# A change to a kernel

A Trainium2 kernel in raw Bass. Each change is traced through the code before it is run; then its result is given, and at the end why.

## The inputs

From the reference program:

~~~python
kernel_name = 'mk_gnn_preln_d2_gnn_r8_3482e6'
~~~

The reference program's inputs, by name, type and shape:

~~~text
x: float32 [6250, 512]
src: int32 [100000]
dst: int32 [100000]
edge_attr_4: float32 [100000, 4]
edge_attr_8: float32 [100000, 8]
L0_gnn_Wk: float32 [512, 256]
L0_gnn_bk: float32 [256]
L0_gnn_Wq: float32 [512, 256]
L0_gnn_bq: float32 [256]
L0_gnn_Wv: float32 [512, 256]
L0_gnn_bv: float32 [256]
L0_gnn_Wa: float32 [256, 512]
L0_gnn_ba: float32 [512]
L0_gnn_Wf: float32 [512, 512]
L0_gnn_bf: float32 [512]
L1_gnn_W_up0: float32 [128, 128]
L1_gnn_W_up1: float32 [128, 128]
L1_gnn_W_mlp1: float32 [8, 64]
L1_gnn_W_mlp2: float32 [64, 64]
L1_gnn_W_mlp3: float32 [64, 64]
L1_gnn_W_mlp4: float32 [64, 512]
L1_gnn_W_out0: float32 [256, 128]
L1_gnn_W_out1: float32 [256, 128]
~~~

## The kernel

This version passes the check below. Parts that the changes do not touch are left out, as marked.

~~~python
from contextlib import ExitStack
import concourse.bass as bass
from concourse import mybir
ALU = mybir.AluOpType
ACT = mybir.ActivationFunctionType
AX = mybir.AxisListType
F32 = mybir.dt.float32
F32R = mybir.dt.float32r
BF16 = mybir.dt.bfloat16
I32 = mybir.dt.int32
P = 128
D = 512
# ... lines 13 to 15 left out
MUL = 128
HID = 64
RB = 8
MW = 8 * MUL
U = 4
# ... lines 21 to 25 left out
SILU_2MOM = 1.679177
# ... lines 27 to 31 left out
def after(eng, sem, value):
    if not isinstance(value, int) or value > 0:
        eng.wait_ge(sem, value)
def held(eng, passed):
    eng.sem_inc(passed, 1)
def software_pipeline(eng, tiles, unroll, stages):
    rounds = tiles // unroll
    assert rounds > -(-max(lag for lag, _ in stages) // unroll)
    start = 1 + -(-max(lag for lag, _ in stages) // unroll)
    for t in range(start * unroll):
        for lag, stage in stages:
            if t >= lag:
                stage((t - lag) // unroll, (t - lag) % unroll)
    with eng.Fori(start, rounds) as i:
        for j in range(unroll):
            for lag, stage in stages:
                back = (j - lag) // unroll
                stage(i + back if back else i, (j - lag) % unroll)
    for t in range(rounds * unroll, tiles + max(lag for lag, _ in stages)):
        for lag, stage in stages:
            if t - lag < tiles:
                stage((t - lag) // unroll, (t - lag) % unroll)
def straight_pipeline(count, stages):
    for step in range(count + max(lag for lag, _ in stages)):
        for lag, stage in stages:
            if 0 <= step - lag < count:
                stage(step - lag)
# ... lines 59 to 64 left out
class Space:
    def __init__(self, nc, ctx, prefix):
        self.nc, self.ctx, self.prefix = nc, ctx, prefix
    def sb(self, name, shape, dt=F32):
        return self.ctx.enter_context(self.nc.sbuf_tensor(self.prefix + name, shape, dt))
    def ps(self, name, shape):
        return self.ctx.enter_context(self.nc.psum_tensor(self.prefix + name, shape, F32))
    def sem(self, name):
        return self.ctx.enter_context(self.nc.semaphore(self.prefix + name))
    def cleared_sem(self, name):
        return self.nc.alloc_semaphore(name=self.prefix + name)
def build_setup(nc, w, dram, n_rows, groups):
    half_groups = groups // 2
    with ExitStack() as ctx:
# ... lines 79 to 92 left out
        spans = s.sb("spans", [1, groups * U], I32)
# ... lines 94 to 105 left out
        def _(sync):
# ... lines 107 to 127 left out
            sync.dma_start(w["base"][:, :], dram["base"].to_broadcast([P, groups])).then_inc(base_in, 16)
            sync.dma_start(w["start"][:, :], dram["start"].to_broadcast([P, groups * U])).then_inc(base_in, 16)
# ... lines 130 to 132 left out
        def _(act):
# ... lines 134 to 138 left out
            for half in range(2):
                lo, hi = half * HID, (half + 1) * HID
                act.dma_start(mlp4[lo:hi, :], dram["L1_gnn_W_mlp4"]).then_inc(loaded, 16)
                act.dma_start(w["mlp1"][half * RB:(half + 1) * RB, lo:hi], dram["L1_gnn_W_mlp1"]).then_inc(loaded, 16)
                act.dma_start(w["mlp2"][lo:hi, lo:hi], dram["L1_gnn_W_mlp2"]).then_inc(loaded, 16)
                for copy in range(2):
                    act.dma_start(w["mlp3"][lo:hi, half, copy * HID:(copy + 1) * HID], dram["L1_gnn_W_mlp3"]).then_inc(loaded, 16)
            act.wait_ge(loaded, 16 * N_LOADED)
        @block.gpsimd
        def _(pool):
            pool.memset(w["mlp1"][:, :], 0.0).then_inc(cleared, 1)
            pool.memset(w["mlp2"][:, :], 0.0).then_inc(cleared, 1)
            pool.memset(w["mlp3"][:, :, :], 0.0).then_inc(cleared, 1)
# ... lines 152 to 162 left out
        def _(dve):
# ... lines 164 to 173 left out
            dve.tensor_tensor(from_base[:, :, :], least[:, :, :], group_base, ALU.subtract).then_inc(from_base_ready, 1)
            dve.wait_ge(from_base_ready, 1)
            dve.tensor_scalar(offset[:, :, :], from_base[:, :, :], float(P - SPAN), None, ALU.min).then_inc(offset_ready, 1)
# ... lines 177 to 180 left out
            dve.tensor_tensor(span_i[:, :, :], most[:, :, :], start[:, :, :], ALU.subtract).then_inc(span_ready, 1)
# ... lines 182 to 193 left out
            dve.tensor_tensor(w["wqkv_lo"][:, :, :], wqkv[:, :, :], w["wqkv_hi"][:, :, :].bitcast(F32), ALU.subtract)
            dve.tensor_tensor(w["mlp4_lo"][:, :], mlp4[:, :], w["mlp4_hi"][:, :].bitcast(F32), ALU.subtract)
            k = (SILU_2MOM / HID ** 0.5) / (2 * MUL) ** 0.5 / 10.0
            for c, factor in enumerate((k, k / 3.0 ** 0.5, k, k)):
                dve.tensor_scalar(w["wout"][:, c, :], wout[:, c, :], factor, None, ALU.mult)
def build_order(nc, w, dram, n_rows, n_edges):
    columns = n_edges // P
    groups = n_edges // (U * P)
    half_groups = groups // 2
    buckets = n_rows // BUCKET
    with ExitStack() as ctx:
# ... lines 205 to 226 left out
        spans = s.sb("spans", [1, groups], I32)
        widest = s.sb("widest", [1, 1])
        both = s.sb("both", [1, 1])
        ps_total = s.ps("ps_total", [P, buckets])
        ps_later = s.ps("ps_later", [P, buckets])
# ... lines 232 to 237 left out
        def _(sync):
# ... lines 239 to 246 left out
            sync.dma_start(w["src_base"][:, :], dram["src_base"].to_broadcast([P, groups])).then_inc(base_in, 16)
# ... lines 248 to 267 left out
        def _(dve):
# ... lines 269 to 274 left out
            for n in range(buckets):
                after(dve, counted, n - 1)
                dve.tensor_scalar(member[:, n % 2, :], bucket[:, :], float(n), None, ALU.is_equal, ALU.add,
# ... lines 278 to 283 left out
            dve.tensor_tensor(begin[:, :], upto[:, :], total[:, :], ALU.subtract).then_inc(begun, 1)
# ... lines 285 to 295 left out
            dve.tensor_tensor(span[:, :], of_edge[:, :, 1], of_edge[:, :, 0], ALU.subtract).then_inc(located, 1)
            dve.tensor_scalar(base[:, :], of_edge[:, :, 0], float(BUCKET), float(w["last_base"]), ALU.mult,
# ... lines 298 to 302 left out
            for n in range(buckets):
                after(dve, placed, n - 1)
                dve.tensor_scalar(member[:, n % 2, :], bucket[:, :], float(n), None, ALU.is_equal).then_inc(member_ready, 1)
# ... lines 306 to 314 left out
            dve.wait_ge(widest_ready, 1)
            dve.tensor_scalar(both[:, :], widest[:, :], float(SPAN // 2), w["widest"][:, 0:1], ALU.mult,
                              ALU.max).then_inc(widest_ready, 1)
            dve.wait_ge(widest_ready, 2)
            dve.tensor_scalar(w["wide"][:, :], both[:, :], float(SPAN), None, ALU.is_ge)
# ... lines 320 to 325 stand in the diff
        h = s.sb("h", [P, 2, D])
        hT_hi = s.sb("hT_hi", [P, 2, D], F32R)
        hT_lo = s.sb("hT_lo", [P, 2, D], F32R)
        q_out = s.sb("q_out", [P, 2, HD])
        kv_out = s.sb("kv_out", [P, 2, 2 * HD])
        stats = s.sb("stats", [P, 2, 6])
        mv = s.sb("mv", [P, 2, 2])
# ... lines 333 to 341 stand in the diff
        zeroed = s.sem("zeroed")
        (stats_ready, mv_ready, std_ready, rstd_ready, shift_ready, h_ready, xh_ready, turned, hi_ready, lo_ready,
         multiplied, q_ready, kv_ready) = (s.sem(n) for n in (
             "stats_ready", "mv_ready", "std_ready", "rstd_ready", "shift_ready", "h_ready", "xh_ready", "turned",
             "hi_ready", "lo_ready", "multiplied", "q_ready", "kv_ready"))
        dve_passed = s.sem("dve_passed")
        sorted_out = [s.sem(f"sorted_out{n}") for n in range(8)]
        block = ctx.enter_context(nc.Block())
        @block.sync
        def _(sync):
            def load(i, n):
                t, j = 4 * i + n, n % 2
                after(sync, xh_ready, t - 3)
# ... lines 355 to 359 left out
                sync.dma_start(dram["msg_rows_t"][t, :, :], w["zeros"][:, :]).then_inc(zeroed, 16)
            def store(i, n):
                t, j = 4 * i + n, n % 2
                after(sync, q_ready, t + 1)
                sync.dma_start(dram["q_tab_t"][t, :, :], q_out[:, j, :]).then_inc(out_q[j], 16)
# ... lines 365 to 370 stand in the diff
                sync.wait_ge(out_kv[j], 16 * tiles // 2)
        @block.vector
        def _(dve):
            def moments(i, n):
                t, j = 4 * i + n, n % 2
# ... lines 376 to 390 left out
            def subtract_high(i, n):
                t, j = 4 * i + n, n % 2
                dve.wait_ge(hi_ready, t + 1)
                after(dve, multiplied, t - 1)
                dve.tensor_tensor(hT_lo[:, j, :], ps_t[j][:, :], hT_hi[:, j, :].bitcast(F32),
                                  ALU.subtract).then_inc(lo_ready, 1)
            def add_bias(i, n):
                t, j = 4 * i + n, n % 2
                dve.wait_ge(multiplied, t + 1)
                after(dve, out_q[j], 16 * (2 * i + n // 2))
                dve.tensor_tensor(q_out[:, j, :], ps_q[j][:, :], w["bqkv"][:, 0:HD], ALU.add).then_inc(q_ready, 1)
                after(dve, out_kv[j], 16 * (2 * i + n // 2))
                dve.tensor_tensor(kv_out[:, j, :], ps_kv[j][:, :], w["bqkv"][:, HD:3 * HD],
                                  ALU.add).then_inc(kv_ready, 1)
            def add_residual(i, n):
                t, j = 4 * i + n, n % 2
# ... lines 407 to 412 stand in the diff
                t, j = 4 * i + n, n % 2
                act.wait_ge(mv_ready, t + 1)
                after(act, rstd_ready, t - 1)
                act.activation(std[:, j, :], mv[:, j, 1:2], ACT.Sqrt, bias=w["eps"][:, :]).then_inc(std_ready, 1)
            def normalise(i, n):
# ... lines 418 to 420 left out
                after(act, xh_ready, t - 1)
                act.activation(h[:, j, :], x[:, n, :], ACT.Relu, bias=shift[:, j, :],
                               scale=rstd[:, j, :]).then_inc(h_ready, 1)
            def copy_turned(i, n):
                t, j = 4 * i + n, n % 2
                act.wait_ge(turned, t + 1)
# ... lines 427 to 432 stand in the diff
                after(pool, sorted_out[t % 8], 16 * (t // 8))
                pool.indirect_dma_start(dram["record"], bass.IndirectOffsetOnAxis(ap=w["spot"][:, t:t + 1], axis=0),
                                        w["record"][:, t, :], None).then_inc(sorted_out[t % 8], 16)
            for n in range(8):
                pool.wait_ge(sorted_out[n], 16 * (columns // 8))
        @block.tensor
        def _(pe):
            def turn(i, n):
                t, j = 4 * i + n, n % 2
                pe.wait_ge(h_ready, t + 1)
                after(pe, lo_ready, t - 1)
                for c in range(D // P):
                    last = pe.transpose(ps_t[j][:, c * P:(c + 1) * P], h[:, j, c * P:(c + 1) * P], w["ident"][:, :])
                last.then_inc(turned, 1)
            def multiply(i, n):
                t, j = 4 * i + n, n % 2
                pe.wait_ge(lo_ready, t + 1)
                after(pe, q_ready, t - 1)
                after(pe, kv_ready, t - 1)
                for out, lo, hi in ((ps_q[j], 0, HD), (ps_kv[j], HD, 3 * HD)):
                    for c in range(D // P):
                        high, low = (part[:, j, c * P:(c + 1) * P] for part in (hT_hi, hT_lo))
                        w_high, w_low = (w[part][:, c, lo:hi] for part in ("wqkv_hi", "wqkv_lo"))
                        pe.matmul(out[:, :], high, w_high, start=(c == 0), stop=False)
                        pe.matmul(out[:, :], high, w_low, start=False, stop=False)
# ... lines 458 to 463 stand in the diff
    G2 = 2 * U
    with ExitStack() as ctx:
        s = Space(nc, ctx, "at_")
        recv = s.sb("recv", [P, 2, U], I32)
        send = s.sb("send", [P, 2, U], I32)
# ... lines 469 to 476 left out
        earlier = s.sb("earlier", [P, U, P])
# ... lines 478 to 488 left out
        ps_q = s.ps("ps_q", [P, 2, U, HD])
        ps_b = s.ps("ps_b", [P, U, D])
# ... lines 491 to 493 left out
        gathered = [s.sem(f"gathered{n}") for n in range(3)]
        record_in = [s.sem(f"record_in{n}") for n in range(4)]
        idx_in = record_in[0:2]
        window_in = [s.sem(f"window_in{n}") for n in range(3)]
        scattered = [s.sem(f"scattered{r}") for r in range(NREP)]
        (place_ready, same_ready, turned, near_t_ready, spread, prod_ready, score_ready, earlier_ready, rank_ready,
         first_ready, row_f_ready, row_ready, exp_ready, msg_ready, summed, sums_ready, passed) = (s.sem(n) for n in (
             "place_ready", "same_ready", "turned", "near_t_ready", "spread", "prod_ready", "score_ready",
             "earlier_ready", "rank_ready", "first_ready", "row_f_ready", "row_ready", "exp_ready",
             "msg_ready", "summed", "sums_ready", "passed"))
        block = ctx.enter_context(nc.Block())
        def scatters_done(eng, i, slot):
# ... lines 506 to 508 left out
            eng.wait_ge(scattered[r], 16 * ((G2 // NREP) * i + slot // NREP + 1))
        def sync_program(sync, windowed):
# ... lines 511 to 535 left out
            if windowed:
                straight_pipeline(groups, [(0, load_records), (1, load_window)])
            else:
                software_pipeline(sync, tiles, G2, [(0, load)])
        def pool_program(pool, windowed):
# ... lines 541 to 551 left out
            def scatter(i, slot):
                b, u = slot // U, slot % U
                r = slot % NREP
                k = G2 * i + slot
                pool.wait_ge(sums_ready, k + 1)
                after(pool, scattered[r], 16 * ((G2 // NREP) * i + slot // NREP))
# ... lines 558 to 573 left out
            if windowed:
                straight_pipeline(groups, [(0, gather_sorted), (2, add_window)])
                pool.wait_ge(scattered[0], 16 * groups)
            else:
                software_pipeline(pool, tiles, G2, [(0, gather), (10, scatter)])
                for r in range(NREP):
                    pool.wait_ge(scattered[r], 16 * tiles // NREP)
        def vector_program(dve, windowed):
            def attend(i, slot):
# ... lines 583 to 587 left out
                after(dve, summed, U * (g - 1))
# ... lines 589 to 591 left out
                dve.tensor_scalar(off[:, :], recv[:, b, :], w["spare_f"][:, 0:1], None, ALU.subtract).then_inc(place_ready, 1)
# ... lines 593 to 614 left out
                for u in range(U):
                    last = dve.tensor_tensor(
# ... lines 617 to 619 left out
                last.then_inc(msg_ready, 1)
            def find_near(g):
                dve.wait_ge(record_in[g % 4], 16 * (g // 4 + 1))
                after(dve, same_ready, g)
                dve.tensor_scalar(place[:, :], record[:, g % 4, :, 0], w["src_base"][:, g:g + 1], None,
                                  ALU.subtract).then_inc(place_ready, 1)
                dve.wait_ge(place_ready, g + 1)
                after(dve, summed, g - 2)
# ... lines 628 to 639 left out
            def weigh_values(g):
                b = g % 2
                dve.wait_ge(exp_ready, g + 1)
                after(dve, summed, g - 1)
# ... lines 644 to 646 left out
            if windowed:
                straight_pipeline(groups, [(1, score_edges), (0, find_near), (1, weigh_values)])
            else:
                software_pipeline(dve, tiles, G2, [(U, attend)])
        def scalar_program(act, windowed):
            def exponentials(i, slot):
# ... lines 653 to 657 left out
                after(act, summed, U * (g - 1))
                act.activation(m[:, b, :, HD:AW], score[:, b, :].rearrange("p (u h) -> p u h", h=H),
                               ACT.Exp, scale=float(DK) ** -0.5).then_inc(exp_ready, 1)
            def copy_sums(i, slot):
                b, u = slot // U, slot % U
                k = G2 * i + slot
                act.wait_ge(summed, k + 1)
# ... lines 665 to 670 left out
            def window_exponentials(g):
                act.wait_ge(score_ready, g + 1)
                after(act, summed, g - 1)
                act.activation(m[:, g % 2, :, HD:AW], score[:, g % 2, :].rearrange("p (u h) -> p u h", h=H),
                               ACT.Exp, scale=float(DK) ** -0.5).then_inc(exp_ready, 1)
            def copy_window(g):
                act.wait_ge(summed, g + 1)
                after(act, scattered[0], 16 * (g - 1))
                act.copy(sums[:, g % 2, 0, :], ps_window[g % 2]).then_inc(sums_ready, 1)
            if windowed:
                straight_pipeline(groups, [(1, window_exponentials), (2, copy_window), (0, copy_turned)])
            else:
                software_pipeline(act, tiles, G2, [(U, exponentials), (G2, copy_sums)])
        def tensor_program(pe, windowed):
            def add_up(i, slot):
                b, u = slot // U, slot % U
                g = 2 * i + b
                k = G2 * i + slot
# ... lines 689 to 692 left out
                pe.matmul(ps_sum[u], same[:, b, u, :], m[:, b, u, :], start=True, stop=True).then_inc(summed, 1)
            def turn_near(g):
                pe.wait_ge(same_ready, g + 1)
                after(pe, near_t_ready, g - 1)
                for u in range(U):
                    last = pe.transpose(ps_turned[g % 2][:, u * P:(u + 1) * P], near[:, g % 3, u, :], w["ident"][:, :])
                last.then_inc(turned, 1)
# ... lines 700 to 706 left out
            def add_window(g):
                pe.wait_ge(msg_ready, g + 1)
                after(pe, sums_ready, g - 1)
                for u in range(U):
                    last = pe.matmul(ps_window[g % 2], near[:, g % 3, u, :], m[:, g % 2, u, :],
                                     start=(u == 0), stop=(u == U - 1))
                last.then_inc(summed, 1)
            if windowed:
                straight_pipeline(groups, [(2, add_window), (1, spread_queries), (0, turn_near)])
            else:
                software_pipeline(pe, tiles, G2, [(G2, add_up)])
# ... lines 718 to 732 left out
def build_update(nc, w, dram, n_rows):
    tiles = n_rows // P
    with ExitStack() as ctx:
# ... lines 736 to 757 left out
        ps_a = s.ps("ps_a", [P, HD])
        ps_1 = [s.ps(f"ps_1{j}", [P, 4 * P]) for j in range(2)]
        ps_2 = [s.ps(f"ps_2{j}", [P, D]) for j in range(2)]
        ps_h = s.ps("ps_h", [P, D])
        ps_s = [s.ps(f"ps_s{j}", [P, D]) for j in range(2)]
        part_in = [s.sem(f"part_in{j}") for j in range(2)]
        out_s = [s.sem(f"out_s{j}") for j in range(2)]
        names = ("tot_ready", "empty_ready", "den_ready", "rden_ready", "a_ready", "a_turned", "aT_ready", "multiplied1",
                 "r1T_ready", "hi_ready", "lo_ready", "wf_split", "multiplied2", "dense_ready", "x2_ready", "stats_ready", "mv_ready", "std_ready",
                 "rstd_ready", "shift_ready", "h_ready", "h_turned", "hT_ready", "multiplied3", "s_ready")
        (tot_ready, empty_ready, den_ready, rden_ready, a_ready, a_turned, aT_ready, multiplied1, r1T_ready,
         hi_ready, lo_ready, wf_split, multiplied2, dense_ready, x2_ready, stats_ready, mv_ready, std_ready, rstd_ready, shift_ready, h_ready,
         h_turned, hT_ready, multiplied3, s_ready) = (s.sem(n) for n in names)
        dve_passed = s.sem("dve_passed")
        block = ctx.enter_context(nc.Block())
        @block.sync
        def _(sync):
# ... lines 775 to 783 left out
            software_pipeline(sync, tiles, 2, [(0, load), (12, store)])
# ... lines 785 to 787 left out
        def _(dve):
            dve.tensor_copy(wf_hi[:, :, :], w["wf"][:, :, :]).then_inc(wf_split, 1)
            dve.wait_ge(wf_split, 1)
            dve.tensor_tensor(wf_lo[:, :, :], w["wf"][:, :, :], wf_hi[:, :, :].bitcast(F32), ALU.subtract).then_inc(wf_split, 1)
            def subtract_high(i, j):
# ... lines 793 to 795 left out
                dve.tensor_tensor(r1T_lo[:, j, :, :], r1T[:, j, :, :], r1T_hi[:, j, :, :].bitcast(F32),
                                  ALU.subtract).then_inc(lo_ready, 1)
# ... lines 798 to 836 left out
            def copy_turned(i, j):
# ... lines 838 to 840 left out
                dve.tensor_copy(hT[:, j, :], ps_h[:, :]).then_inc(hT_ready, 1)
            software_pipeline(dve, tiles, 2, [(9, copy_turned), (6, scales), (0, normalise_sums), (3, subtract_high), (5, add_residual)])
        @block.scalar
        def _(act):
# ... lines 845 to 849 left out
            def relu1(i, j):
                t = 2 * i + j
                act.wait_ge(multiplied1, t + 1)
                after(act, lo_ready, t - 1)
# ... lines 854 to 866 left out
            def normalise(i, j):
# ... lines 868 to 870 left out
                act.activation(h[:, j, 0, :], w["xh"][:, t, 0:MUL], ACT.Relu, bias=shift[:, j, :],
                               scale=rstd[:, j, :]).then_inc(h_ready, 1)
                act.activation(h[:, j, 1:4, :], w["xh"][:, t, MUL:D].rearrange("p (u m) -> p m u", m=3), ACT.Relu,
                               bias=shift[:, j, :], scale=rstd[:, j, :]).then_inc(h_ready, 1)
            def copy_s(i, j):
# ... lines 876 to 878 left out
                act.mul(s_out[:, j, :], ps_s[j][:, :], float(MUL) ** -0.5).then_inc(s_ready, 1)
            software_pipeline(act, tiles, 2, [(6, deviation), (1, copy_aT), (3, round_r1T), (2, relu1), (11, copy_s), (7, normalise)])
        @block.tensor
        def _(pe):
            pe.wait_ge(wf_split, 2)
            def turn_a(i, j):
# ... lines 885 to 887 left out
                for c in range(2):
                    last = pe.transpose(ps_a[:, c * P:(c + 1) * P], a[:, j, c * P:(c + 1) * P], w["ident"][:, :])
                last.then_inc(a_turned, 1)
            def layer1(i, j):
                t = 2 * i + j
                pe.wait_ge(aT_ready, t + 1)
                after(pe, r1T_ready, 4 * (t - 1))
                for o in range(4):
                    for c in range(2):
                        last = pe.matmul(ps_1[j][:, o * P:(o + 1) * P], w["wa"][:, c, o * P:(o + 1) * P], aT[:, j, c, :],
                                         start=(c == 0), stop=(c == 1))
                last.then_inc(multiplied1, 1)
            def layer2(i, j):
                t = 2 * i + j
                pe.wait_ge(lo_ready, t + 1)
                after(pe, dense_ready, t - 1)
                for c in range(4):
                    pe.matmul(ps_2[j][:, :], r1T_hi[:, j, c, :], wf_hi[:, c, :], start=(c == 0), stop=False)
                    pe.matmul(ps_2[j][:, :], r1T_hi[:, j, c, :], wf_lo[:, c, :], start=False, stop=False)
                    last = pe.matmul(ps_2[j][:, :], r1T_lo[:, j, c, :], wf_hi[:, c, :], start=False, stop=(c == 3))
                last.then_inc(multiplied2, 1)
            def turn_h(i, j):
# ... lines 910 to 912 left out
                for c in range(4):
                    last = pe.transpose(ps_h[:, c * P:(c + 1) * P], h[:, j, c, :], w["ident"][:, :])
                last.then_inc(h_turned, 1)
            def up(i, j):
# ... lines 917 to 919 left out
                for c in range(4):
                    last = pe.matmul(ps_s[j][:, c * P:(c + 1) * P], hT[:, j, c * P:(c + 1) * P],
                                     w["wup"][:, min(c, 1), :], start=True, stop=True)
                last.then_inc(multiplied3, 1)
            software_pipeline(pe, tiles, 2, [(1, turn_a), (2, layer1), (4, layer2), (10, up), (8, turn_h)])
def build_messages(nc, w, dram, n_edges):
    tiles = n_edges // P
    G2 = 2 * U
    with ExitStack() as ctx:
        s = Space(nc, ctx, "ms_")
        send = s.sb("send", [P, 2, U], I32)
# ... lines 931 to 941 stand in the diff
        place = s.sb("place", [P, 2, U])
        near = s.sb("near", [P, 2, U, PAD + SPAN])
        near_y = s.sb("near_y", [P, 2, U, 4 * (PAD + SPAN) + PAD])
        earlier = s.sb("earlier", [P, U, P])
        rank = s.sb("rank", [P, U])
        first = s.sb("first", [P, U])
        off = s.sb("off", [P, U])
        row_f = s.sb("row_f", [P, U])
        row = [s.sb(f"row{n}", [P, 1], I32) for n in range(G2)]
        dot1 = s.sb("dot1", [P, 2, MUL])
        dot2 = s.sb("dot2", [P, MUL])
# ... lines 953 to 971 stand in the diff
            return near_y[:, b, :, PAD:].rearrange("p u (m c) -> p u m c", m=4)[:, :, :, 0:SPAN]
        def sync_program(sync, windowed):
            def load(i, slot):
                if slot % U:
# ... lines 976 to 984 stand in the diff
                    after(sync, row_f_ready, g - 1)
                held(sync, passed)
                after(sync, to_y_ready, g - 1)
                held(sync, passed)
# ... lines 989 to 998 left out
            software_pipeline(sync, tiles, G2, [(0, load)])
        def indices_in(eng, i, b, windowed):
            eng.wait_ge(idx_in[b], (48 if windowed else 64) * (i + 1))
        def pool_program(pool, windowed):
            def gather(i, slot):
                b, u = slot // U, slot % U
                k = G2 * i + slot
                if u == 0:
                    indices_in(pool, i, b, windowed)
                after(pool, prods_ready, k - G2 + 1)
# ... lines 1009 to 1011 left out
            def add_to_rows(i, slot):
                k = G2 * i + slot
# ... lines 1014 to 1029 left out
            if windowed:
                software_pipeline(pool, tiles, G2, [(0, gather), (G2, add_to_window)])
                pool.wait_ge(scattered, 16 * tiles // U)
            else:
                software_pipeline(pool, tiles, G2, [(0, gather), (7, add_to_rows)])
                pool.wait_ge(scattered, 16 * tiles)
        def vector_program(dve, windowed):
            def receivers(i, slot):
# ... lines 1038 to 1042 left out
                dve.tensor_tensor(place[:, b, :], recv[:, b, :], w["start"][:, bass.ds(g * U, U)],
                                  ALU.subtract).then_inc(place_ready, 1)
                dve.wait_ge(place_ready, g + 1)
                after(dve, summed, U * (g - 1))
# ... lines 1047 to 1051 left out
            def shared_receivers(i, slot):
# ... lines 1053 to 1057 left out
                after(dve, summed, U * (g - 1))
# ... lines 1059 to 1068 left out
                dve.tensor_scalar(off[:, :], recv[:, b, :], w["spare_f"][:, 0:1], None, ALU.subtract).then_inc(off_ready, 1)
                dve.wait_ge(rank_ready, g + 1)
                dve.tensor_scalar(first[:, :], rank[:, :], 0.0, None, ALU.is_equal).then_inc(first_ready, 1)
                dve.wait_ge(first_ready, g + 1)
                dve.wait_ge(off_ready, g + 1)
                dve.tensor_tensor(row_f[:, :], first[:, :], off[:, :], ALU.mult).then_inc(row_f_ready, 1)
                dve.wait_ge(row_f_ready, g + 1)
                for u in range(U):
# ... lines 1077 to 1090 stand in the diff
                dve.wait_ge(gathered[slot], 16 * (i + 1))
                dve.wait_ge(dot1_ready, k + 1)
                after(dve, dot_ready, k)
                dve.scalar_tensor_tensor(out=dot2[:, :], in0=node[:, slot, 2, :], scalar=y[:, b, u, 2:3], in1=dot1[:, j, :],
                                         op0=ALU.mult, op1=ALU.add).then_inc(dot2_ready, 1)
# ... lines 1096 to 1099 left out
            def products(i, slot):
                j = slot % 2
                k = G2 * i + slot
                dve.wait_ge(weighed, k + 1)
                after(dve, summed, k - 1)
# ... lines 1105 to 1108 left out
                                  node[:, slot, 1:4, :], ALU.mult)
                dve.wait_ge(dot_ready, k + 1)
                dve.tensor_tensor(prods[:, j, 5, :], wts[:, 3, :], dot[:, j, :], ALU.mult).then_inc(prods_ready, 1)
            if windowed:
                dve.memset(near[:, :, :, :].rearrange("p b u c -> p (b u c)"), 0.0).then_inc(padded, 1)
# ... lines 1114 to 1140 stand in the diff
                if u == 0:
                    indices_in(act, i, b, windowed)
                act.wait_ge(gathered[slot], 16 * (i + 1))
                after(act, dot2_ready, k - 1)
                act.activation(dot1[:, j, :], node[:, slot, 1, :], ACT.Copy, scale=y[:, b, u, 1:2]).then_inc(dot1_ready, 1)
            def copy_group(i, slot):
# ... lines 1147 to 1150 left out
                act.wait_ge(summed, U * (g + 1))
                after(act, scattered, 16 * (g - 1))
                for half in range(2):
                    act.copy(sums[:, b, :].rearrange("p (n k) -> p k n", k=8)[:, half * 4:(half + 1) * 4, :],
                             ps_m[b][:, half * D:(half + 1) * D].rearrange("p (k n) -> p k n", k=4)).then_inc(sums_ready, 1)
            def copy_tile(i, slot):
                k = G2 * i + slot
                act.wait_ge(summed, k + 1)
                after(act, scattered, 16 * (k - 1))
                for half in range(2):
# ... lines 1161 to 1196 stand in the diff
            def add_up(i, slot):
                b, u, j = slot // U, slot % U, slot % 2
                g = 2 * i + b
                k = G2 * i + slot
                if u == 0:
# ... lines 1202 to 1209 left out
                pe.matmul(ps_m[j][:, 7 * MUL:8 * MUL], to[:, b, u, :], prods[:, j, 5, :],
                          start=True, stop=True).then_inc(summed, 1)
            def add_up_window(i, slot):
                b, u, j = slot // U, slot % U, slot % 2
                g = 2 * i + b
                k = G2 * i + slot
                if u == 0:
                    after(pe, sums_ready, 2 * (g - 1))
                    for half in range(2):
                        pe.matmul(ps_m[b][:, half * D:(half + 1) * D], w["zero"][:, 0:P], w["zero"][:, :],
# ... lines 1220 to 1226 left out
                for block_of_row in range(3):
                    add(block_of_row * P, block_of_row, near_y[:, b, u, PAD:2 * PAD + SPAN])
                add(3 * P - PAD, 3, near_y[:, b, u, 0:PAD + SPAN])
                pe.matmul(ps_m[b][:, 4 * P:7 * P].rearrange("p (k n) -> p k n", k=3)[:, :, bass.ds(offset, SPAN)],
                          prods[:, j, 4, :], planes(b)[:, u, 1:4, :], start=False, stop=(u == U - 1),
# ... lines 1232 to 1238 stand in the diff
        @block.gpsimd
        def _(pool):
            by_path(pool, w["wide"], pool_program)
        @block.vector
        def _(dve):
# ... lines 1244 to 1250 left out
def build_output(nc, w, dram, n_rows):
    tiles = n_rows // P
    TERMS = [((0, 0), (7, 1)), ((4, 2), (1, 3)), ((5, 2), (2, 3)), ((6, 2), (3, 3))]
    with ExitStack() as ctx:
# ... lines 1255 to 1258 left out
        ps_t = [s.ps(f"ps_t{n}", [P, D]) for n in range(4)]
        ps_o = [s.ps(f"ps_o{n}", [P, D]) for n in range(4)]
        tot_in = [s.sem(f"tot_in{n}") for n in range(4)]
        stored = [s.sem(f"stored{j}") for j in range(2)]
        turned, totT_ready, multiplied, out_ready = (s.sem(n) for n in (
            "turned", "totT_ready", "multiplied", "out_ready"))
        block = ctx.enter_context(nc.Block())
        def sync_program(sync, windowed):
            def load(i, n):
                t = 4 * i + n
                if windowed:
                    after(sync, multiplied, t - 3)
# ... lines 1271 to 1278 left out
            software_pipeline(sync, tiles, 4, [(0, load), (4, store)])
            for j in range(2):
                sync.wait_ge(stored[j], 16 * tiles // 2)
        def vector_program(dve, windowed):
            def add_residual(i, n):
                t = 4 * i + n
                dve.wait_ge(multiplied, t + 1)
# ... lines 1286 to 1291 left out
            software_pipeline(dve, tiles, 4, [(0, add_residual)])
        def scalar_program(act, windowed):
            def copy_turned(i, n):
                t = 4 * i + n
                for half in range(2):
                    act.wait_ge(turned, 2 * t + half + 1)
                    after(act, multiplied, t - 1)
                    act.copy(totT[:, n % 2, half * D:(half + 1) * D], ps_t[2 * (n % 2) + half][:, :]).then_inc(totT_ready, 1)
            if not windowed:
                software_pipeline(act, tiles, 4, [(0, copy_turned)])
        def tensor_program(pe, windowed):
            def turn(i, n):
# ... lines 1304 to 1306 left out
                for half in range(2):
                    for c in range(4):
                        last = pe.transpose(ps_t[2 * (n % 2) + half][:, c * P:(c + 1) * P],
                                            tot[:, n, half * D + c * P:half * D + (c + 1) * P], w["ident"][:, :])
                    last.then_inc(turned, 1)
            def multiply(i, n):
# ... lines 1313 to 1320 left out
                for o, terms in enumerate(TERMS):
                    for a, (block_of_row, weight) in enumerate(terms):
                        last = pe.matmul(ps_o[n][:, o * MUL:(o + 1) * MUL], by_block[:, block_of_row, :],
                                         w["wout"][:, weight, :], start=(a == 0), stop=(a == 1))
                last.then_inc(multiplied, 1)
            software_pipeline(pe, tiles, 4, [(0, multiply)] if windowed else [(0, turn), (1, multiply)])
# ... lines 1327 to 1338 left out
def build(nc, dram, n_rows, n_edges):
    groups = n_edges // (U * P)
    def scratch(name, shape, dt=F32):
        return nc.dram_tensor(name, shape, dt, kind="Internal").ap()
    dram["q_tab"] = scratch("q_tab", (n_rows, HD))
    dram["kv_tab"] = scratch("kv_tab", (n_rows, 2 * HD))
    dram["s_tab"] = scratch("s_tab", (n_rows, D))
    dram["att_sum"] = [scratch(f"att_sum{r}", (n_rows, AW)) for r in range(NREP)]
    msg_sum = scratch("msg_sum", (n_rows * MW,))
    dram["msg_rows"] = msg_sum.rearrange("(n k) -> n k", k=MW)
    dram["msg_cols"] = msg_sum.rearrange("(c k) -> c k", c=P)
    dram["base"] = scratch("base", (1, groups), I32)
# ... lines 1351 to 1356 stand in the diff
    dram["span"] = scratch("span", (1, groups * U), I32)
    by_tile = "(t p) n -> t p n"
    for name in ("q_tab", "kv_tab", "s_tab", "msg_rows", "out"):
        dram[name + "_t"] = dram[name].rearrange(by_tile, p=P)
    dram["att_sum_t"] = [table.rearrange(by_tile, p=P) for table in dram["att_sum"]]
    with ExitStack() as ctx:
        s = Space(nc, ctx, "w_")
        w = {
            "xh": s.sb("xh", [P, n_rows // P, D]),
            "mlp1": s.sb("mlp1", [2 * RB, P]),
            "mlp2": s.sb("mlp2", [P, P]),
            "mlp3": s.sb("mlp3", [P, 2, P]),
# ... lines 1369 to 1372 left out
            "before": s.sb("before", [P, P]),
            "iota_f": s.sb("iota_f", [P, P]),
            "spare_f": s.sb("spare_f", [P, 1]),
            "base": s.sb("base", [P, groups], I32),
            "start": s.sb("start", [P, groups * U]),
            "offset": s.sb("offset", [1, groups * U], I32),
            "zero": s.sb("zero", [P, 4 * MUL], BF16),
            "src_base": s.sb("src_base", [P, groups], I32),
# ... lines 1381 to 1384 left out
        with ExitStack() as first_layer:
# ... lines 1386 to 1394 left out
            with ExitStack() as projection:
                s = Space(nc, projection, "w_")
                w |= {
# ... lines 1398 to 1401 left out
                    "record": s.sb("record", [P, n_edges // P, 2], I32),
                    "spot": s.sb("spot", [P, n_edges // P], I32),
                }
                with nc.cleanup_on_exit():
                    build_setup(nc, w, dram, n_rows, groups)
                    build_order(nc, w, dram, n_rows, n_edges)
                build_project(nc, w, dram, n_rows, n_edges)
            build_attention(nc, w, dram, n_edges)
            build_update(nc, w, dram, n_rows)
        build_messages(nc, w, dram, n_edges)
# ... lines 1412 to 1415 left out
def layout(inputs):
# ... lines 1417 to 1420 left out
    n_rows, n_edges = node_rows(n), edge_rows(e)
    groups = n_edges // (U * P)
# ... lines 1423 to 1426 left out
    for name, a in (("src", src), ("dst", dst)):
        full = np.full(n_edges, n, a.dtype)
        full[:e] = a
        arrays[name + "_row"] = full.reshape(groups, 1, U * P)
        arrays[name + "_col"] = np.ascontiguousarray(full.reshape(groups, U, P).transpose(0, 2, 1))
    y = np.asarray(inputs["edge_attr_4"])
    full = np.zeros((n_edges, 4), y.dtype)
    full[:e] = y
    arrays["y"] = np.ascontiguousarray(full.reshape(groups, U, P, 4).transpose(0, 2, 1, 3)).reshape(groups, P, U * 4)
    radial = np.asarray(inputs["edge_attr_8"])
    full = np.zeros((n_edges, RB), radial.dtype)
    full[:e] = radial
    arrays["radial"] = np.ascontiguousarray(
        full.reshape(groups, 2, 2 * P, RB).transpose(0, 1, 3, 2)).reshape(groups, 2 * RB, 2 * P)
    return arrays, n_rows, n_edges
def kernel(**inputs):
# ... lines 1443 to 1445 left out
    arrays, n_rows, n_edges = layout(inputs)
    nc = bacc.Bacc("TRN2", target_bir_lowering=False, num_devices=1)
    dram, by_name = {}, {}
    for name, a in arrays.items():
        by_name[f"in_{name}"] = a
        dram[name] = nc.dram_tensor(f"in_{name}", a.shape, mybir.dt.from_np(a.dtype), kind="ExternalInput").ap()
    dram["out"] = nc.dram_tensor("out", (n_rows, D), F32, kind="ExternalOutput").ap()
    build(nc, dram, n_rows, n_edges)
    result = run_bass_kernel_spmd(nc, [by_name], core_ids=[0])
    return result.results[0]["out"][:np.asarray(inputs["x"]).shape[0]]
~~~

## The check

Each version is built for the chip and then run in the instruction-level simulator with its race detector on. The run must end, and the outputs must be finite and agree with the reference within bounds. A version can fail by a data race, a semaphore race, a deadlock, NaN or inf, wrong values, a read of memory that it has not written, or a refusal by the build. The simulator fills memory that was never written with NaN and refuses most reads of bytes that still belong to an earlier tile.

## Change 1, to the kernel above

~~~diff
--- before.py
+++ after.py
@@ -320,6 +320,7 @@
 def build_project(nc, w, dram, n_rows, n_edges):
     tiles = n_rows // P
     columns = n_edges // P
+    groups = n_edges // (U * P)
     with ExitStack() as ctx:
         s = Space(nc, ctx, "pj_")
         x = s.sb("x", [P, 4, D])
@@ -333,9 +334,20 @@
         std = s.sb("std", [P, 2, 1])
         rstd = s.sb("rstd", [P, 2, 1])
         shift = s.sb("shift", [P, 2, 1])
+        radial = s.sb("radial", [2 * RB, 4, 2 * P])
+        h3 = x[:, 0:2, :]
+        h1 = x[:, 2, :].rearrange("p (b e) -> p b e", b=2)
+        h2 = x[:, 3, :].rearrange("p (b e) -> p b e", b=2)
+        parts = [hT_hi[:, 0, :], hT_hi[:, 1, :], hT_lo[:, 0, :], hT_lo[:, 1, :]]
         ps_t = [s.ps(f"ps_t{j}", [P, D]) for j in range(2)]
         ps_q = [s.ps(f"ps_q{j}", [P, HD]) for j in range(2)]
         ps_kv = [s.ps(f"ps_kv{j}", [P, 2 * HD]) for j in range(2)]
+        ps_hidden = [ps_t[0][:, n * 2 * P:(n + 1) * 2 * P] for n in range(2)]
+        ps_last = ps_kv
+        radial_in = [s.sem(f"radial_in{n}") for n in range(4)]
+        parts_out = [s.sem(f"parts_out{n}") for n in range(4)]
+        (hidden1, hidden2, hidden3, h1_ready, h2_ready, h3_ready, parts_ready) = (s.sem(n) for n in (
+            "hidden1", "hidden2", "hidden3", "h1_ready", "h2_ready", "h3_ready", "parts_ready"))
         x_in = [s.sem(f"x_in{n}") for n in range(4)]
         out_q = [s.sem(f"out_q{j}") for j in range(2)]
         out_kv = [s.sem(f"out_kv{j}") for j in range(2)]
@@ -365,6 +377,17 @@
                 after(sync, kv_ready, t + 1)
                 sync.dma_start(dram["kv_tab_t"][t, :, :], kv_out[:, j, :]).then_inc(out_kv[j], 16)
             software_pipeline(sync, tiles, 4, [(0, load), (0, clear), (7, store)])
+            def load_radial(g):
+                n = g % 4
+                after(sync, hidden1, g - 3)
+                sync.dma_start(radial[:, n, :], dram["radial"][g, :, :]).then_inc(radial_in[n], 16)
+            def store_parts(g):
+                n = g % 4
+                sync.wait_ge(parts_ready, g + 1)
+                sync.dma_start(dram["parts"][g, :, :], parts[n].bitcast(F32)).then_inc(parts_out[n], 16)
+            straight_pipeline(groups, [(0, load_radial), (3, store_parts)])
+            for n in range(4):
+                sync.wait_ge(parts_out[n], 16 * len(range(n, groups, 4)))
             sync.wait_ge(zeroed, 16 * (NREP + 1) * tiles)
             for j in range(2):
                 sync.wait_ge(out_q[j], 16 * tiles // 2)
@@ -407,6 +430,11 @@
                 dve.wait_ge(h_ready, t + 1)
                 dve.tensor_tensor(w["xh"][:, t, :], x[:, n, :], h[:, j, :], ALU.add).then_inc(xh_ready, 1)
             software_pipeline(dve, tiles, 4, [(1, scales), (3, add_residual), (4, subtract_high), (6, add_bias), (0, moments)])
+            def split_h3(g):
+                dve.wait_ge(h3_ready, g + 1)
+                dve.tensor_tensor(parts[g % 4][HID:P, :], h3[HID:P, g % 2, :], parts[g % 4][HID:P, :].bitcast(F32),
+                                  ALU.subtract).then_inc(parts_ready, 1)
+            straight_pipeline(groups, [(0, split_h3)])
         @block.scalar
         def _(act):
             def deviation(i, n):
@@ -427,6 +455,26 @@
                 after(act, multiplied, t - 1)
                 act.copy(hT_hi[:, j, :], ps_t[j][:, :]).then_inc(hi_ready, 1)
             software_pipeline(act, tiles, 4, [(1, deviation), (4, copy_turned), (2, normalise)])
+            def silu1(g):
+                act.wait_ge(hidden1, g + 1)
+                after(act, hidden2, g - 1)
+                act.activation(h1[:, g % 2, :], ps_hidden[0], ACT.Silu, scale=float(RB) ** -0.5).then_inc(h1_ready, 1)
+            def silu2(g):
+                act.wait_ge(hidden2, g + 1)
+                after(act, hidden3, g - 1)
+                act.activation(h2[:, g % 2, :], ps_hidden[1], ACT.Silu,
+                               scale=SILU_2MOM * float(HID) ** -0.5).then_inc(h2_ready, 1)
+            def silu3(g):
+                act.wait_ge(hidden3, g + 1)
+                if g >= 4:
+                    act.wait_ge(parts_out[g % 4], 16 * (g // 4))
+                act.activation(parts[g % 4], ps_last[g % 2][:, :], ACT.Silu, scale=SILU_2MOM * float(HID) ** -0.5)
+                after(act, parts_ready, g - 1)
+                act.activation(h3[HID:P, g % 2, :], ps_last[g % 2][HID:P, :], ACT.Silu,
+                               scale=SILU_2MOM * float(HID) ** -0.5).then_inc(h3_ready, 1)
+            act.wait_ge(xh_ready, tiles)
+            act.wait_ge(multiplied, tiles)
+            straight_pipeline(groups, [(2, silu3), (1, silu2), (0, silu1)])
         @block.gpsimd
         def _(pool):
             for t in range(columns):
@@ -458,6 +506,24 @@
                         last = pe.matmul(out[:, :], low, w_high, start=False, stop=(c == D // P - 1))
                 last.then_inc(multiplied, 1)
             software_pipeline(pe, tiles, 4, [(5, multiply), (3, turn)])
+            def layer1(g):
+                pe.wait_ge(radial_in[g % 4], 16 * (g // 4 + 1))
+                after(pe, h1_ready, g)
+                pe.matmul(ps_hidden[0], w["mlp1"][:, :], radial[:, g % 4, :], start=True, stop=True).then_inc(hidden1, 1)
+            def layer2(g):
+                pe.wait_ge(h1_ready, g + 1)
+                after(pe, h2_ready, g)
+                pe.matmul(ps_hidden[1], w["mlp2"][:, :], h1[:, g % 2, :], start=True, stop=True).then_inc(hidden2, 1)
+            def layer3(g):
+                pe.wait_ge(h2_ready, g + 1)
+                after(pe, h3_ready, g - 1)
+                for half in range(2):
+                    last = pe.matmul(ps_last[g % 2][:, half * 2 * P:(half + 1) * 2 * P], w["mlp3"][:, half, :], h2[:, g % 2, :],
+                                     start=True, stop=True)
+                last.then_inc(hidden3, 1)
+            pe.wait_ge(lo_ready, tiles)
+            pe.wait_ge(kv_ready, tiles)
+            straight_pipeline(groups, [(2, layer3), (1, layer2), (0, layer1)])
 def build_attention(nc, w, dram, n_edges):
     tiles = n_edges // P
     groups = tiles // U
@@ -931,11 +997,7 @@
         recv = s.sb("recv", [P, 2, U], I32)
         recv_row = s.sb("recv_row", [P, 2, U, P], I32)
         y = s.sb("y", [P, 2, U, 4])
-        radial = s.sb("radial", [2 * RB, 2, 2 * P])
-        h1 = s.sb("h1", [P, 2 * P])
-        h2 = s.sb("h2", [P, 2 * P])
-        h3 = s.sb("h3", [P, 2, U * P])
-        h3_parts = s.sb("h3_parts", [P, 2, U * P], F32R)
+        h3_parts = s.sb("h3_parts", [P, 2, U * P])
         node = s.sb("node", [P, G2, 4, MUL])
         to = s.sb("to", [P, 2, U, P])
         to_y = s.sb("to_y", [P, 2, U, 4, P])
@@ -953,19 +1015,18 @@
         dot = s.sb("dot", [P, 2, MUL])
         prods = s.sb("prods", [P, 2, 6, MUL])
         sums = s.sb("sums", [P, 2, MW])
-        ps_h = [s.ps(f"ps_h{n}", [P, U * P]) for n in range(2)]
         ps_w = [s.ps(f"ps_w{n}", [P, 4 * MUL]) for n in range(2)]
         ps_m = [s.ps(f"ps_m{n}", [P, MW]) for n in range(2)]
         idx_in = [s.sem(f"idx_in{b}") for b in range(2)]
-        mlp_in = [s.sem(f"mlp_in{b}") for b in range(2)]
+        parts_in = [s.sem(f"parts_in{b}") for b in range(2)]
         gathered = [s.sem(f"gathered{n}") for n in range(G2)]
         names = ("scattered", "place_ready", "to_ready", "earlier_ready", "rank_ready", "first_ready", "off_ready",
                  "row_f_ready", "row_ready", "to_y_ready", "dot1_ready", "dot2_ready", "dot_ready", "prods_ready",
-                 "hidden", "h1_ready", "h2_ready", "h3_ready", "parts_ready", "weighed", "summed",
+                 "weighed", "summed",
                  "sums_ready", "passed", "padded")
         (scattered, place_ready, to_ready, earlier_ready, rank_ready, first_ready, off_ready,
          row_f_ready, row_ready, to_y_ready, dot1_ready, dot2_ready, dot_ready, prods_ready,
-         hidden, h1_ready, h2_ready, h3_ready, parts_ready, weighed, summed,
+         weighed, summed,
          sums_ready, passed, padded) = (s.sem(n) for n in names)
         block = ctx.enter_context(nc.Block())
         def planes(b):
@@ -976,9 +1037,9 @@
                     return
                 b = slot // U
                 g = 2 * i + b
-                after(sync, hidden, 4 * (g - 1))
+                after(sync, weighed, U * (g - 1))
                 held(sync, passed)
-                sync.dma_start(radial[:, b, :], dram["radial"][g, :, :]).then_inc(mlp_in[b], 16)
+                sync.dma_start(h3_parts[:, b, :], dram["parts"][g, :, :]).then_inc(parts_in[b], 16)
                 if windowed:
                     after(sync, place_ready, g - 1)
                 else:
@@ -1077,14 +1138,6 @@
                     after(dve, scattered, 16 * (U * (g - 2) + u + 1))
                     dve.tensor_scalar(row[U * b + u][:, :], row_f[:, u:u + 1], w["spare_f"][:, 0:1], None,
                                       ALU.add).then_inc(row_ready, 1)
-            def split_h3(i, slot):
-                if slot % U:
-                    return
-                b = slot // U
-                g = 2 * i + b
-                dve.wait_ge(h3_ready, g + 1)
-                dve.tensor_tensor(h3_parts[HID:P, b, :], h3[HID:P, b, :], h3_parts[HID:P, b, :].bitcast(F32),
-                                  ALU.subtract).then_inc(parts_ready, 1)
             def dots(i, slot):
                 b, u, j = slot // U, slot % U, slot % 2
                 k = G2 * i + slot
@@ -1114,27 +1167,8 @@
                 dve.memset(near_y[:, :, :, :].rearrange("p b u c -> p (b u c)"), 0.0).then_inc(padded, 1)
                 dve.wait_ge(padded, 2)
             receivers_stage = receivers if windowed else shared_receivers
-            software_pipeline(dve, tiles, G2, [(3, receivers_stage), (4, split_h3), (5, dots), (6, products)])
+            software_pipeline(dve, tiles, G2, [(3, receivers_stage), (5, dots), (6, products)])
         def scalar_program(act, windowed):
-            def silu(i, slot):
-                layer, b = (0, 1, None, 2)[slot % U], slot // U
-                g = 2 * i + b
-                if layer is None:
-                    return
-                n = 3 * b + layer
-                act.wait_ge(hidden, 4 * g + (layer + 1 if layer < 2 else 4))
-                if layer == 0:
-                    act.activation(h1[:, :], ps_h[n % 2][:, 0:2 * P], ACT.Silu, scale=float(RB) ** -0.5).then_inc(h1_ready, 1)
-                elif layer == 1:
-                    act.activation(h2[:, :], ps_h[n % 2][:, 0:2 * P], ACT.Silu,
-                                   scale=SILU_2MOM * float(HID) ** -0.5).then_inc(h2_ready, 1)
-                else:
-                    after(act, weighed, U * (g - 1))
-                    act.activation(h3_parts[:, b, :], ps_h[n % 2][:, :], ACT.Silu,
-                                   scale=SILU_2MOM * float(HID) ** -0.5)
-                    after(act, parts_ready, g - 1)
-                    act.activation(h3[HID:P, b, :], ps_h[n % 2][HID:P, :], ACT.Silu,
-                                   scale=SILU_2MOM * float(HID) ** -0.5).then_inc(h3_ready, 1)
             def first_dot(i, slot):
                 b, u, j = slot // U, slot % U, slot % 2
                 k = G2 * i + slot
@@ -1161,36 +1195,18 @@
                     act.copy(sums[:, slot % 2, half * D:(half + 1) * D],
                              ps_m[slot % 2][:, half * D:(half + 1) * D]).then_inc(sums_ready, 1)
             if windowed:
-                software_pipeline(act, tiles, G2, [(0, silu), (4, first_dot), (7, copy_group)])
+                software_pipeline(act, tiles, G2, [(4, first_dot), (7, copy_group)])
             else:
-                software_pipeline(act, tiles, G2, [(0, silu), (4, first_dot), (7, copy_tile)])
+                software_pipeline(act, tiles, G2, [(4, first_dot), (7, copy_tile)])
         def tensor_program(pe, windowed):
-            def mlp(i, slot):
-                layer, b = (0, 1, 2, 2)[slot % U], slot // U
-                half = slot % U - 2
-                g = 2 * i + b
-                n = 3 * b + layer
-                if layer == 0:
-                    pe.wait_ge(mlp_in[b], 16 * (i + 1))
-                    after(pe, h2_ready, g)
-                    pe.matmul(ps_h[n % 2][:, 0:2 * P], w["mlp1"][:, :], radial[:, b, :],
-                              start=True, stop=True).then_inc(hidden, 1)
-                elif layer == 1:
-                    pe.wait_ge(h1_ready, g + 1)
-                    after(pe, h3_ready, g)
-                    pe.matmul(ps_h[n % 2][:, 0:2 * P], w["mlp2"][:, :], h1[:, :], start=True, stop=True).then_inc(hidden, 1)
-                else:
-                    pe.wait_ge(h2_ready, g + 1)
-                    pe.matmul(ps_h[n % 2][:, half * 2 * P:(half + 1) * 2 * P], w["mlp3"][:, half, :], h2[:, :],
-                              start=True, stop=True).then_inc(hidden, 1)
             def weigh(i, slot):
                 b, u = slot // U, slot % U
                 g = 2 * i + b
                 k = G2 * i + slot
                 if u == 0:
-                    pe.wait_ge(parts_ready, g + 1)
+                    pe.wait_ge(parts_in[b], 16 * (i + 1))
                 after(pe, prods_ready, k - 1)
-                parts = h3_parts[:, b, u * P:(u + 1) * P]
+                parts = h3_parts[:, b, u * P:(u + 1) * P].bitcast(F32R)
                 pe.matmul(ps_w[slot % 2][:, :], parts, w["mlp4_hi"][:, :], start=True, stop=False)
                 pe.matmul(ps_w[slot % 2][:, :], parts, w["mlp4_lo"][:, :],
                           start=False, stop=True).then_inc(weighed, 1)
@@ -1232,7 +1248,7 @@
                           skip_group_check=True)
                 add(7 * P - PAD, 5, near[:, b, u, :]).then_inc(summed, 1)
             add_up_stage = add_up_window if windowed else add_up
-            software_pipeline(pe, tiles, G2, [(0, mlp), (6, weigh), (7, add_up_stage)])
+            software_pipeline(pe, tiles, G2, [(6, weigh), (7, add_up_stage)])
         @block.sync
         def _(sync):
             by_path(sync, w["wide"], sync_program)
@@ -1351,6 +1367,7 @@
     dram["src_base"] = scratch("src_base", (1, groups), I32)
     dram["src_span"] = scratch("src_span", (1, groups), I32)
     dram["record"] = scratch("record", (n_edges, 2), I32)
+    dram["parts"] = scratch("parts", (groups, P, U * P))
     dram["record_g"] = dram["record"].rearrange("(g p u) k -> g p (u k)", p=P, u=U)
     dram["offset"] = scratch("offset", (1, groups * U), I32)
     dram["start"] = scratch("start", (1, groups * U))
~~~

### Trace

1. The hunks, in order.
   - `build_project` gains `groups`.
   - New buffer `radial` [16, 4, 256]. Views: `h3` = x slots 0 and 1, `h1` = x slot 2, `h2` = x slot 3, `parts` = the four halves of `hT_hi` and `hT_lo`.
   - PSUM views: `ps_hidden` = two 256-column slices of `ps_t[0]`; `ps_last` = `ps_kv`.
   - New semaphores: `radial_in` (4), `parts_out` (4) and seven counters.
   - Sync gains `load_radial` and `store_parts`; DVE gains `split_h3`; ACT gains `silu1`, `silu2`, `silu3`; PE gains `layer1`, `layer2`, `layer3`.
   - `build_messages` loses its MLP, with `ps_h` and its semaphores. It loads `h3_parts` from `dram["parts"]` on `parts_in[b]`, and `weigh` bitcasts to F32R.
   - `build` gains the DRAM scratch `parts`.

2. The x aliases. Could `h1`, `h2` or `h3` overwrite an x tile still in use? x is read by the moments, by `normalise` and by `add_residual`. ACT runs `act.wait_ge(xh_ready, tiles)` before its first silu, and `xh_ready` is raised by `add_residual`, which waits for `h_ready`. The last x load also precedes that add. Closed.

3. The `parts` aliases. `hT_hi` is read by DVE in `subtract_high` and by PE in `multiply`; `hT_lo` is read by PE. ACT waits for `multiplied` at `tiles`, and every `multiply` waits for `lo_ready`. All readers and the DVE writes are therefore behind that wait.

4. First PE writes into the old PSUM tiles. `ps_t[0]` was last read by ACT `copy_turned` and by DVE `subtract_high`; the latter waits for `hi_ready` and raises `lo_ready`. PE waits for `lo_ready` and `kv_ready` at `tiles`. The second also covers the `add_bias` reads of `ps_kv`. The handover is ordered.

5. The radial ring. `load_radial(g)` waits for `hidden1` ≥ g-3. At g=4 that is 1, so layer1(0) has read slot 0. At g=7 it is 4, so layer1(3) has read slot 3. `layer1(g)` waits for `radial_in[g%4]` at 16*(g//4+1), and two loads of one slot are separated by a PE consumer. Closed.

6. The `h1` and `h2` slots. `silu1(2)` writes `h1` slot 0 after `hidden2` ≥ 1, which is layer2(0). `silu2(2)` writes `h2` slot 0 after `hidden3` ≥ 1, layer3(0). Both rings have depth 2 and both counts fit.

7. `parts`, `h3` and `ps_last`.
   - `silu3(4)` waits for `parts_out[0]` ≥ 16, the store of group 0.
   - The `h3` write at g=2 waits for `parts_ready` ≥ 1, so `split_h3(0)` has read slot 0.
   - `layer3(2)` waits for `h3_ready` ≥ 1, so both ACT reads of `ps_last[0]` have been issued in order on a strict FIFO engine and the second has finished.
   - `split_h3` reads rows written by the first activation, and the increment sits on the later one.
   The counts hold.

8. Do the orders of the four straight pipelines form a cycle? At step s PE does layer3(s-2), layer2(s-1), layer1(s), and ACT does silu3(s-2), silu2(s-1), silu1(s). At step 0, layer1(0) feeds silu1(0). At step 1, layer2(0) needs `h1_ready` 1, and layer1(1) needs `h1_ready` ≥ 1, already there. At step 2, layer3(0) needs `h2_ready` 1, supplied by silu2(0). Sync issues load(4) before store(1), and load(4)'s own wait needs only layer1(0). At the last steps only layer3 and silu3 remain. No cycle appears.

9. The PSUM banks of `ps_hidden`. `ps_t[0]` is [P, 512] fp32, 2048 bytes per partition, exactly one bank. `ps_hidden[0]` is bytes 0 to 1023 and `ps_hidden[1]` is bytes 1024 to 2047 of that bank, both over all four quadrants. The Trainium skill's PSUM page states that a TensorE write and a ScalarE read in one bank and quadrant at the same time collide even at disjoint columns, and that the hardware does not arbitrate. Is each pair ordered?
   - `layer2(g)` writing half 1 against `silu1(g)` reading half 0: `pe.wait_ge(h1_ready, g + 1)` orders them.
   - `silu1(g+1)` against `layer2(g)`: PE issues layer2(g) before layer1(g+1), and MATMULs complete in program order, so `hidden1` at g+2 implies layer2(g) is complete.
   - `layer1(g+1)` writing half 0 against `silu2(g)` reading half 1: `layer1(g+1)` waits for `radial_in` and `after(pe, h1_ready, g + 1)`. That covers silu1(g), not silu2(g). `silu2(g)` waits for `hidden2` ≥ g+1, raised by the immediately preceding PE instruction. No wait on `h2_ready` that covers silu2(g) stands before layer1(g+1).

10. Numbers for that last pair. At step 1, `layer2(0)` passes with `h1_ready` = 1. `layer1(1)` follows with `h1_ready` ≥ 1 already met and radial slot 1 loaded without a ring wait. ACT has no silu3 at this step and waits at `hidden2` ≥ 1. When layer2(0) ends, ACT starts reading columns 256 to 511 while PE streams into columns 0 to 255 of the same bank. At g=5, layer1(6) wants `h1_ready` ≥ 6 and silu2(5) wants `hidden2` ≥ 6; again neither waits for the other. silu3(4) may delay silu2(5) there, but that is timing, not ordering. For the last group no layer1 follows. The removed code gated layer 0 with `after(pe, h2_ready, g)` and used two separate tensors `ps_h`.

11. `ps_last`: `ps_kv[0]` and `ps_kv[1]` are each 512 columns, so adjacent groups use different banks. The two halves of layer3 sit in one bank, but `hidden3` rises only after both.

12. `build_messages`. `after(sync, weighed, U * (g - 1))`: at g=2 this is 4, so all four tiles of group 0 have read slot 0. `weigh` at u=0 waits for `parts_in[b]` at 16*(i+1). `dram["parts"]` is fully written before project ends, through the final `parts_out` waits. The DMA keeps a 4-byte dtype on both sides after the bitcasts, and `store_parts` waits for the split, so the rows carry high and low parts. ACT and PE drop their MLP stages together and sync's load now waits for `weighed`, so no waiter on `hidden` is left. Most of the `by_path` and allocator lines are left out; the added `radial` takes 4 KiB per partition in project.

13. Forecast. Values, rings and drains look consistent, and no cycle is visible. The fault met first is the one of steps 9 and 10: `layer1(g+1)` and `silu2(g)` touch the bank of `ps_t[0]` from two engines with nothing ordering them, from group 0 on. A race detector that includes PSUM bank conflicts should report it.

Verdict before the run: it fails with a data race (chance of passing: 14 in 100).

### Result

The version failed with a data race.

~~~text
PsumBankConflict: PSUM bank conflict (core 0): Activation READ(pj_ps_t0) and the earlier PE WRITE(pj_ps_t0) both use PSUM bank 0, partitions 0-31, and nothing orders them: the earlier instruction is PE instruction #1405 and engine Activation is only synchronized with PE instructions through #1404.
Prior Instruction I-9061 :  PE Matmult wait:S[pj_h1_ready]>=1 out=[dt.float32@pj_ps_t0_set:[[512, 128], [1, 256]]] in=[dt.float32@pj_radial_set+256:[[1024, 16], [1, 256]], dt.float32@w_mlp1_set:[[128, 16], [1, 128]]] start_tensor_calc=True stop_tensor_calc=True tile_size=(32, 128) tile_position=(0, 0)  update:S[pj_hidden1]++1
Current Instruction I-3147 : ACT Activation wait:S[pj_hidden2]>=1 out=[dt.float32@pj_x_set+1536:[[2048, 128], [1, 256]]] in=[dt.float32@pj_ps_t0_set+256:[[512, 128], [1, 256]], 0, 0.209897125, 0] func=ActivationFunctionType.Silu  update:S[pj_h2_ready]++1
~~~

## Trying a fix

Steps 9 and 10 found it: PE instruction #1405 is `layer1(1)` (radial offset 256, `h1_ready` >= 1), while the Activation is `silu2(0)` reading `pj_ps_t0` from column 256, synchronized only through #1404. The two hidden layers need separate banks, as `ps_h` had.

~~~diff
--- before.py
+++ after.py
@@ -343,5 +343,5 @@
         ps_q = [s.ps(f"ps_q{j}", [P, HD]) for j in range(2)]
         ps_kv = [s.ps(f"ps_kv{j}", [P, 2 * HD]) for j in range(2)]
-        ps_hidden = [ps_t[0][:, n * 2 * P:(n + 1) * 2 * P] for n in range(2)]
+        ps_hidden = [ps_t[n][:, 0:2 * P] for n in range(2)]
         ps_last = ps_kv
         radial_in = [s.sem(f"radial_in{n}") for n in range(4)]
~~~

`layer1` and `silu1` now use `ps_t[0]`, `layer2` and `silu2` use `ps_t[1]`; the existing `h1_ready` and `h2_ready` waits order reuse of each bank. The opening `lo_ready` wait covers the old readers of both tensors. No space or wait is added, so no new cycle arises. The remaining risk is a hidden fault in the later parts of the change, such as the messages stage, which the first run may not have reached. Chance of passing: 84 in 100.

The patched version passed the check.

The run confirms the bank conflict of steps 9 and 10 and shows no second fault behind it in this check; the patched version was not run on a chip. The patch cures the fault by separating the banks. It adds no wait, so `layer1(g+1)` may still overlap `silu2(g)`, and it gives up no part of the change. Separate banks are not the only cure: a wait for `h2_ready` at g before `layer1(g)`, as the removed code had, would also order the pair; that was not run.

## Why change 1 failed

The deciding rule is the bank rule of the Trainium skill's page on PSUM: two engines in one bank and quadrant at the same time collide, even at disjoint columns. Before the change, neighbouring layers alternated between the two `ps_h` tensors, and layer 0 of the next group also waited for `h2_ready`.

By that page a run on a chip would go wrong if the accesses overlap in time: the hardware raises `PSUM_COLLISION` without stalling, and colliding reads mostly return wrong data. This kernel on a chip: not run.

The trace in hindsight. The forecast was right. Steps 9 and 10 decided it and hold: the reported pair and its wait values are those of step 10.

The last steps in step 8 are told wrongly: only in the very last one do `layer3` and `silu3` remain alone. In the one before it, `layer2` and `silu2` of the last group still run. This forms no cycle and did not touch the verdict.

Step 12 noted that most of the `by_path` and allocator lines are left out; the verdict did not rest on them.

To carry over. When two intermediate results share a PSUM bank and quadrant as column slices, check each access to one slice against each access to the other by a different engine, reads and writes alike, for an order, since waits that protect each slice's own bytes do not by themselves order the bank.
